# Row sums of the first two CIN layers moved from VectorE reductions to ScalarE accumulating copies, with new semaphores

A Trainium2 kernel in raw Bass, reviewed for correctness before it was run.

## The reference

~~~python
import numpy as np
import jax
import jax.numpy as jnp
def _softmax(x, axis=-1):
    return jax.nn.softmax(x, axis=axis)
def _gelu(x):
    return jax.nn.gelu(x, approximate=True)
def _silu(x):
    return jax.nn.silu(x)
def _sigmoid(x):
    return jax.nn.sigmoid(x)
def _layernorm(x, axis=-1, eps=1e-05):
    m = jnp.mean(x, axis=axis, keepdims=True)
    v = jnp.var(x, axis=axis, keepdims=True)
    return (x - m) / jnp.sqrt(v + eps)
def _scatter_add(tgt, idx, src, axis=0):
    return tgt.at[idx].add(src)
def _segment_sum(src, seg, n):
    return jax.ops.segment_sum(src, seg, n)
kernel_name = 'mk_dlrm_tower_d1_rec_r8_dcca1a'
def setup_inputs(seed: int=0):
    np.random.seed(seed)
    _w = jnp.asarray
    def _rec_inputs():
        import jax
        import jax.numpy as jnp
        _tk = jax.random.key(seed)
        dense_ctx = jax.random.normal(jax.random.fold_in(_tk, 190), (1024, 16), jnp.float32)
        ids = jnp.stack([jax.random.randint(jax.random.fold_in(_tk, 200 + f), (1024,), 0, v, jnp.int32) for f, v in enumerate([12500, 1250, 12500, 125000, 12500, 1250, 1250, 1000, 1000, 1250, 12500, 12500, 125000, 125000, 1250, 12500, 12500, 125000, 1250, 1000, 1000, 125000, 125000, 125000, 125000, 1000, 12500, 125000, 12500, 1250, 125000, 1000])], axis=1)
        tbl_0 = 0.05 * jax.random.normal(jax.random.fold_in(_tk, 500 + 0), (12500, 16), jnp.float32)
        tbl_1 = 0.05 * jax.random.normal(jax.random.fold_in(_tk, 500 + 1), (1250, 16), jnp.float32)
        tbl_2 = 0.05 * jax.random.normal(jax.random.fold_in(_tk, 500 + 2), (12500, 16), jnp.float32)
        tbl_3 = 0.05 * jax.random.normal(jax.random.fold_in(_tk, 500 + 3), (125000, 16), jnp.float32)
        tbl_4 = 0.05 * jax.random.normal(jax.random.fold_in(_tk, 500 + 4), (12500, 16), jnp.float32)
        tbl_5 = 0.05 * jax.random.normal(jax.random.fold_in(_tk, 500 + 5), (1250, 16), jnp.float32)
        tbl_6 = 0.05 * jax.random.normal(jax.random.fold_in(_tk, 500 + 6), (1250, 16), jnp.float32)
        tbl_7 = 0.05 * jax.random.normal(jax.random.fold_in(_tk, 500 + 7), (1000, 16), jnp.float32)
        tbl_8 = 0.05 * jax.random.normal(jax.random.fold_in(_tk, 500 + 8), (1000, 16), jnp.float32)
        tbl_9 = 0.05 * jax.random.normal(jax.random.fold_in(_tk, 500 + 9), (1250, 16), jnp.float32)
        tbl_10 = 0.05 * jax.random.normal(jax.random.fold_in(_tk, 500 + 10), (12500, 16), jnp.float32)
        tbl_11 = 0.05 * jax.random.normal(jax.random.fold_in(_tk, 500 + 11), (12500, 16), jnp.float32)
        tbl_12 = 0.05 * jax.random.normal(jax.random.fold_in(_tk, 500 + 12), (125000, 16), jnp.float32)
        tbl_13 = 0.05 * jax.random.normal(jax.random.fold_in(_tk, 500 + 13), (125000, 16), jnp.float32)
        tbl_14 = 0.05 * jax.random.normal(jax.random.fold_in(_tk, 500 + 14), (1250, 16), jnp.float32)
        tbl_15 = 0.05 * jax.random.normal(jax.random.fold_in(_tk, 500 + 15), (12500, 16), jnp.float32)
        tbl_16 = 0.05 * jax.random.normal(jax.random.fold_in(_tk, 500 + 16), (12500, 16), jnp.float32)
        tbl_17 = 0.05 * jax.random.normal(jax.random.fold_in(_tk, 500 + 17), (125000, 16), jnp.float32)
        tbl_18 = 0.05 * jax.random.normal(jax.random.fold_in(_tk, 500 + 18), (1250, 16), jnp.float32)
        tbl_19 = 0.05 * jax.random.normal(jax.random.fold_in(_tk, 500 + 19), (1000, 16), jnp.float32)
        tbl_20 = 0.05 * jax.random.normal(jax.random.fold_in(_tk, 500 + 20), (1000, 16), jnp.float32)
        tbl_21 = 0.05 * jax.random.normal(jax.random.fold_in(_tk, 500 + 21), (125000, 16), jnp.float32)
        tbl_22 = 0.05 * jax.random.normal(jax.random.fold_in(_tk, 500 + 22), (125000, 16), jnp.float32)
        tbl_23 = 0.05 * jax.random.normal(jax.random.fold_in(_tk, 500 + 23), (125000, 16), jnp.float32)
        tbl_24 = 0.05 * jax.random.normal(jax.random.fold_in(_tk, 500 + 24), (125000, 16), jnp.float32)
        tbl_25 = 0.05 * jax.random.normal(jax.random.fold_in(_tk, 500 + 25), (1000, 16), jnp.float32)
        tbl_26 = 0.05 * jax.random.normal(jax.random.fold_in(_tk, 500 + 26), (12500, 16), jnp.float32)
        tbl_27 = 0.05 * jax.random.normal(jax.random.fold_in(_tk, 500 + 27), (125000, 16), jnp.float32)
        tbl_28 = 0.05 * jax.random.normal(jax.random.fold_in(_tk, 500 + 28), (12500, 16), jnp.float32)
        tbl_29 = 0.05 * jax.random.normal(jax.random.fold_in(_tk, 500 + 29), (1250, 16), jnp.float32)
        tbl_30 = 0.05 * jax.random.normal(jax.random.fold_in(_tk, 500 + 30), (125000, 16), jnp.float32)
        tbl_31 = 0.05 * jax.random.normal(jax.random.fold_in(_tk, 500 + 31), (1000, 16), jnp.float32)
        _rk = jax.random.fold_in(_tk, 7)
        W_top1 = 0.0693375 * jax.random.normal(jax.random.fold_in(_tk, 801), (208, 512), jnp.float32)
        W_top2 = 0.0441942 * jax.random.normal(jax.random.fold_in(_tk, 802), (512, 256), jnp.float32)
        W_top3 = 0.0625 * jax.random.normal(jax.random.fold_in(_tk, 803), (256, 1), jnp.float32)
        b_top1 = jnp.zeros((512,), jnp.float32)
        b_top2 = jnp.zeros((256,), jnp.float32)
        return (dense_ctx, ids, tbl_0, tbl_1, tbl_2, tbl_3, tbl_4, tbl_5, tbl_6, tbl_7, tbl_8, tbl_9, tbl_10, tbl_11, tbl_12, tbl_13, tbl_14, tbl_15, tbl_16, tbl_17, tbl_18, tbl_19, tbl_20, tbl_21, tbl_22, tbl_23, tbl_24, tbl_25, tbl_26, tbl_27, tbl_28, tbl_29, tbl_30, tbl_31, W_top1, b_top1, W_top2, b_top2, W_top3)
    dense_ctx, ids, tbl_0, tbl_1, tbl_2, tbl_3, tbl_4, tbl_5, tbl_6, tbl_7, tbl_8, tbl_9, tbl_10, tbl_11, tbl_12, tbl_13, tbl_14, tbl_15, tbl_16, tbl_17, tbl_18, tbl_19, tbl_20, tbl_21, tbl_22, tbl_23, tbl_24, tbl_25, tbl_26, tbl_27, tbl_28, tbl_29, tbl_30, tbl_31, W_top1, b_top1, W_top2, b_top2, W_top3 = _rec_inputs()
    def _L0_rec_setup():
        import jax, jax.numpy as jnp
        import numpy as np
        B, M, D = (2048, 32, 16)
        LAYERS = [64, 64, 64]
        key = jax.random.key(seed)
        ks = jax.random.split(key, 4)
        inp = {'embeddings': jax.random.normal(ks[0], (B, M, D), dtype=jnp.float32)}
        hk_1 = M
        for i, hk in enumerate(LAYERS):
            scale = (2.0 / (M * hk_1 + hk)) ** 0.5
            inp[f'W{i}'] = jax.random.normal(ks[i + 1], (M, hk_1, hk), dtype=jnp.float32) * scale
            hk_1 = hk
        return inp
    _L0_rec_all = _L0_rec_setup()
    _L0_rec_in = {k: v for k, v in _L0_rec_all.items() if k in ('W0', 'W1', 'W2')}
    del _L0_rec_all
    return {'dense_ctx': dense_ctx, 'ids': ids, 'tbl_0': tbl_0, 'tbl_1': tbl_1, 'tbl_2': tbl_2, 'tbl_3': tbl_3, 'tbl_4': tbl_4, 'tbl_5': tbl_5, 'tbl_6': tbl_6, 'tbl_7': tbl_7, 'tbl_8': tbl_8, 'tbl_9': tbl_9, 'tbl_10': tbl_10, 'tbl_11': tbl_11, 'tbl_12': tbl_12, 'tbl_13': tbl_13, 'tbl_14': tbl_14, 'tbl_15': tbl_15, 'tbl_16': tbl_16, 'tbl_17': tbl_17, 'tbl_18': tbl_18, 'tbl_19': tbl_19, 'tbl_20': tbl_20, 'tbl_21': tbl_21, 'tbl_22': tbl_22, 'tbl_23': tbl_23, 'tbl_24': tbl_24, 'tbl_25': tbl_25, 'tbl_26': tbl_26, 'tbl_27': tbl_27, 'tbl_28': tbl_28, 'tbl_29': tbl_29, 'tbl_30': tbl_30, 'tbl_31': tbl_31, 'W_top1': W_top1, 'b_top1': b_top1, 'W_top2': W_top2, 'b_top2': b_top2, 'W_top3': W_top3, 'L0_rec_W0': _L0_rec_in['W0'], 'L0_rec_W1': _L0_rec_in['W1'], 'L0_rec_W2': _L0_rec_in['W2']}
def reference(dense_ctx, ids, tbl_0, tbl_1, tbl_2, tbl_3, tbl_4, tbl_5, tbl_6, tbl_7, tbl_8, tbl_9, tbl_10, tbl_11, tbl_12, tbl_13, tbl_14, tbl_15, tbl_16, tbl_17, tbl_18, tbl_19, tbl_20, tbl_21, tbl_22, tbl_23, tbl_24, tbl_25, tbl_26, tbl_27, tbl_28, tbl_29, tbl_30, tbl_31, W_top1, b_top1, W_top2, b_top2, W_top3, L0_rec_W0, L0_rec_W1, L0_rec_W2):
    import jax
    import jax.numpy as jnp
    def _L0_rec_ref(embeddings, W0, W1, W2):
        import jax, jax.numpy as jnp
        import numpy as np
        B, M, D = (2048, 32, 16)
        LAYERS = [64, 64, 64]
        x0 = embeddings
        xk = x0
        outs = []
        for W in (W0, W1, W2):
            xk = jax.nn.relu(jnp.einsum('bmd,bhd,mhk->bkd', x0, xk, W))
            outs.append(jnp.sum(xk, axis=2))
        return jnp.concatenate(outs, axis=1)
    e = jnp.stack([tbl_0[ids[:, 0]], tbl_1[ids[:, 1]], tbl_2[ids[:, 2]], tbl_3[ids[:, 3]], tbl_4[ids[:, 4]], tbl_5[ids[:, 5]], tbl_6[ids[:, 6]], tbl_7[ids[:, 7]], tbl_8[ids[:, 8]], tbl_9[ids[:, 9]], tbl_10[ids[:, 10]], tbl_11[ids[:, 11]], tbl_12[ids[:, 12]], tbl_13[ids[:, 13]], tbl_14[ids[:, 14]], tbl_15[ids[:, 15]], tbl_16[ids[:, 16]], tbl_17[ids[:, 17]], tbl_18[ids[:, 18]], tbl_19[ids[:, 19]], tbl_20[ids[:, 20]], tbl_21[ids[:, 21]], tbl_22[ids[:, 22]], tbl_23[ids[:, 23]], tbl_24[ids[:, 24]], tbl_25[ids[:, 25]], tbl_26[ids[:, 26]], tbl_27[ids[:, 27]], tbl_28[ids[:, 28]], tbl_29[ids[:, 29]], tbl_30[ids[:, 30]], tbl_31[ids[:, 31]]], axis=1)
    z = _L0_rec_ref(e, L0_rec_W0, L0_rec_W1, L0_rec_W2)
    z = z.reshape(z.shape[0], -1)
    h = jnp.concatenate([z, dense_ctx], axis=1)
    h = jnp.maximum(h @ W_top1 + b_top1, 0.0)
    h = jnp.maximum(h @ W_top2 + b_top2, 0.0)
    y = h @ W_top3
    return y
_drawn_inputs = setup_inputs
def setup_inputs(seed=0):
    import zlib
    import numpy as np
    out = dict(_drawn_inputs(seed))
    spreads = {'b_top1': (0.0, 2.0), 'b_top2': (0.0, 0.8)}
    factors = {'tbl_0': 8.0,
     'tbl_1': 8.0,
     'tbl_2': 8.0,
     'tbl_3': 8.0,
     'tbl_4': 8.0,
     'tbl_5': 8.0,
     'tbl_6': 8.0,
     'tbl_7': 8.0,
     'tbl_8': 8.0,
     'tbl_9': 8.0,
     'tbl_10': 8.0,
     'tbl_11': 8.0,
     'tbl_12': 8.0,
     'tbl_13': 8.0,
     'tbl_14': 8.0,
     'tbl_15': 8.0,
     'tbl_16': 8.0,
     'tbl_17': 8.0,
     'tbl_18': 8.0,
     'tbl_19': 8.0,
     'tbl_20': 8.0,
     'tbl_21': 8.0,
     'tbl_22': 8.0,
     'tbl_23': 8.0,
     'tbl_24': 8.0,
     'tbl_25': 8.0,
     'tbl_26': 8.0,
     'tbl_27': 8.0,
     'tbl_28': 8.0,
     'tbl_29': 8.0,
     'tbl_30': 8.0,
     'tbl_31': 8.0,
     'L0_rec_W0': 3.626,
     'L0_rec_W1': 8.0,
     'L0_rec_W2': 8.0,
     'dense_ctx': 7.609}
    for name, (base, spread) in spreads.items():
        noise = np.random.default_rng([zlib.crc32(name.encode()), seed]).standard_normal(out[name].shape)
        drawn = base * np.exp(spread * noise) if base else spread * noise
        out[name] = jnp.asarray(drawn.astype(out[name].dtype))
    for name, factor in factors.items():
        out[name] = (out[name] * factor).astype(out[name].dtype)
    return out
~~~

## The kernel before

This version passed the check below.

~~~python
from contextlib import ExitStack
import concourse.bass as bass
from concourse import mybir
F32 = mybir.dt.float32
I32 = mybir.dt.int32
ALU = mybir.AluOpType
ACT = mybir.ActivationFunctionType
AX_X = mybir.AxisListType.X
P = 128
BATCH = 1024
FIELDS = 32
DIM = 16
MAPS = 64
DENSE = 16
HID1, HID2 = 512, 256
ROWS = [12500, 1250, 12500, 125000, 12500, 1250, 1250, 1000, 1000, 1250, 12500, 12500, 125000, 125000, 1250,
        12500, 12500, 125000, 1250, 1000, 1000, 125000, 125000, 125000, 125000, 1000, 12500, 125000, 12500,
        1250, 125000, 1000]
COLS = BATCH * DIM
HALF = 512
PAIR = 2 * HALF
ROWS_OF = [16, 16, 32] + [64] * 15
STEPS = len(ROWS_OF)
FIRST_ROW = [sum(ROWS_OF[:s]) for s in range(STEPS + 1)]
QUART = P // FIELDS
GATHERS_OF = [n // QUART for n in ROWS_OF]
GATHERS = max(GATHERS_OF)
TILES = FIELDS * MAPS // P
SHIFT = [13, 14, 15, 16] + list(range(1, 13))
LOW = 4
GROUP = 2
X0_ROWS = FIELDS + max(SHIFT)
SLOTS = 24
RING = 4
POOL_RING = 4
POOL_OF = {0: (0, 0), 1: (0, 0), 2: (0, 0), STEPS - 2: (5, 4), STEPS - 1: (5, 4)}
POOL_COUNT = [POOL_OF.get(s, (3, 3)) for s in range(STEPS)]
POOL_BEFORE = {0: [], 3: [2, 3, 5], 4: [2, 3, 4, 5], 5: [2, 3, 4, 5, 5]}
GATHERS_AFTER = {1: [1, 1, 8], 2: [1, 1, 4]}
GATHERED_FIRST = 5
AHEAD = {0: (8, 12), 1: (6, 8), 2: (8, 12), 3: (8, 12)}
def columns(s):
    return slice(DIM * FIRST_ROW[s], DIM * FIRST_ROW[s + 1])
def width(s):
    return DIM * ROWS_OF[s]
def half(s):
    return width(s) // 2
def pool_tiles(s, l):
    return list(range(TILES - POOL_COUNT[s][l - 1], TILES)) if l else []
def groups_of(s, l):
    tiles = list(range(TILES - POOL_COUNT[s][l - 1])) if l else list(range(LOW))
    return [tiles[i:i + GROUP] for i in range(0, len(tiles), GROUP)]
STAGES = [(0, 0)] + [x for s in range(STEPS) for x in ((s, 1), (s + 1, 0), (s, 2)) if x[0] < STEPS]
NUMBER = {x: n for n, x in enumerate(STAGES)}
def before(x):
    return sum(len(groups_of(*y)) for y in STAGES[:NUMBER[x]])
def after(x):
    return before(x) + len(groups_of(*x))
def pool_before(x):
    return sum(len(pool_tiles(*y)) for y in STAGES[:NUMBER[x]])
def pool_after(x):
    return pool_before(x) + len(pool_tiles(*x))
LAST = STEPS - 1
CHUNKS = [(0, 6), (6, 10), (10, 14), (14, 17), (17, 18)]
FINAL = len(CHUNKS) - 1
FIRST_A, FIRST_B, SECOND_A, SECOND_B, THIRD = range(5)
PIECES = {}
for c, (_, end) in enumerate(CHUNKS[:FINAL]):
    for piece in (FIRST_A, FIRST_B, SECOND_A, SECOND_B, THIRD):
        PIECES.setdefault(end + min(piece, CHUNKS[c + 1][1] - end - 1), []).append((c, piece))
CHUNK_ROWS = [FIRST_ROW[end] - FIRST_ROW[a] for a, end in CHUNKS]
CHUNK_B = max(CHUNK_ROWS)
def runs(c):
    a, end = CHUNKS[c]
    cuts = [a] + [s for s in range(a + 1, end) if ROWS_OF[s] != ROWS_OF[s - 1]] + [end]
    return list(zip(cuts, cuts[1:]))
def inputs_after(c):
    return sum(2 * 3 * len(runs(i)) for i in range(c + 1)) - (2 if c == FINAL else 0)
H1_TILES, H2_TILES = HID1 // P, HID2 // P
SIGNALS_OF_CHUNK = 5
PIECES_OF_CHUNK = H1_TILES + H2_TILES + 1
def taken_before(s):
    return sum(2 if piece in (FIRST_A, FIRST_B) else 1 for i in range(s) for _, piece in PIECES.get(i, []))
def summed2_after(s):
    return FIRST_ROW[min(s + 1, LAST)] // 2 + (1 if s == LAST else 0)
def copies_after(s, l):
    return 4 * sum(1 for i in range(s + 1) if pool_tiles(i, l + 1))
def slot(s, j):
    return (TILES * s + j) % SLOTS
def cin_tower_kernel(nc, table, ids, id_offset, dense_t, w0_a, w0_b, w0_sq, w1, w2,
                     wt1_a, wt1_b, bt1, wt2, bt2, wt3, x0_rows, out):
    with ExitStack() as ctx:
        def sb(name, shape, dt=F32):
            return ctx.enter_context(nc.sbuf_tensor(name, shape, dt))
        def psum(name, shape):
            return ctx.enter_context(nc.psum_tensor(name, shape, F32))
        def sem(name):
            return ctx.enter_context(nc.semaphore(name))
        ids_sb = sb("ids_sb", [P, BATCH // QUART], I32)
        off_sb = sb("off_sb", [P, 1], I32)
        row_sb = sb("row_sb", [P, BATCH // QUART], I32)
        emb = sb("emb", [P, 2, GATHERS * DIM])
        w0s_sb = sb("w0s_sb", [P, LOW, MAPS])
        wsq_sb = sb("wsq_sb", [P, MAPS])
        w1_sb = sb("w1_sb", [P, TILES, MAPS])
        w2_sb = sb("w2_sb", [P, TILES, MAPS])
        x0g = sb("x0g", [P, PAIR])
        x0bc = sb("x0bc", [P, SLOTS, PAIR])
        prod = sb("prod", [P, RING, GROUP, PAIR])
        squares = sb("squares", [P, PAIR])
        pool_prod = sb("pool_prod", [P, POOL_RING, PAIR])
        x1_sb = sb("x1_sb", [P, PAIR])
        x2_sb = sb("x2_sb", [P, PAIR])
        relu = sb("relu", [P, 3, HALF])
        z = sb("z", [P, 3, BATCH // 2])
        zt_a = sb("zt_a", [P, CHUNK_B])
        zt_b = sb("zt_b", [MAPS + DENSE, BATCH])
        wt1a_sb = sb("wt1a_sb", [P, HID1])
        wt1b_sb = sb("wt1b_sb", [MAPS + DENSE, HID1])
        wt2_sb = sb("wt2_sb", [P, H1_TILES, HID2])
        h1 = sb("h1", [P, H1_TILES, CHUNK_B])
        h2 = sb("h2", [P, H2_TILES, CHUNK_B])
        y_sb = sb("y_sb", [1, CHUNK_B])
        wt3_sb = sb("wt3_sb", [P, HID2 // P])
        bt1_sb = sb("bt1_sb", [P, HID1 // P])
        bt2_sb = sb("bt2_sb", [P, HID2 // P])
        w0a_in = pool_prod[:, 0, 0:LOW * MAPS].rearrange("p (t k) -> p t k", k=MAPS)
        w0b_in = pool_prod[:, 1, 0:LOW * MAPS].rearrange("p (t k) -> p t k", k=MAPS)
        wsq_in = pool_prod[:, 2, 0:MAPS]
        y_ps = [psum(f"y{i}_ps", [P, HALF]) for i in range(2)]
        x1_ps = psum("x1_ps", [P, 2, HALF])
        x2_ps = psum("x2_ps", [P, 2, HALF])
        x0g_ps = psum("x0g_ps", [P, 2, HALF])
        final_ps = [x0g_ps[:, 0, :], x0g_ps[:, 1, :], x1_ps[:, 0, :], x1_ps[:, 1, :]]
        ids_in = sem("ids_in")
        weights_in = sem("weights_in")
        mlp_in = sem("mlp_in")
        rows_done = sem("rows_done")
        gathered = [sem(f"gathered{i}") for i in range(2)]
        scratch_out = [sem(f"scratch_out{i}") for i in range(2)]
        x0g_in = sem("x0g_in")
        bc_in = [[sem(f"bc_in{i}_{g}") for g in range(TILES // GROUP)] for i in range(2)]
        w0_ready = sem("w0_ready")
        x0g_placed = sem("x0g_placed")
        squared = sem("squared")
        squares_used = sem("squares_used")
        products = sem("products")
        products_used = sem("products_used")
        pool_products = sem("pool_products")
        pool_products_used = sem("pool_products_used")
        spread_done = [sem(f"spread{l}_done") for l in range(2)]
        copied = [sem(f"copied{l}") for l in range(2)]
        relu_done = [sem(f"relu{l}_done") for l in range(3)]
        summed = [sem(f"summed{l}") for l in range(3)]
        zt_ready = sem("zt_ready")
        zt_last = sem("zt_last")
        mlp_mm = sem("mlp_mm")
        mlp_act = sem("mlp_act")
        stored = sem("stored")
        def y_bank(x):
            return y_ps[NUMBER[x] % 2]
        block = ctx.enter_context(nc.Block())
        @block.sync
        def _(sp):
            def store_rows(s):
                turn, cols = s % 2, columns(s)
                sp.wait_ge(gathered[turn], 16 * sum(GATHERS_OF[turn:s + 1:2]))
                for a, b in ((0, FIELDS), (FIELDS, X0_ROWS)):
                    sp.dma_start(x0_rows[a:b, cols].rearrange("f (q c) -> f q c", q=QUART),
                                 emb[0:QUART * (b - a), turn, 0:DIM * GATHERS_OF[s]]).then_inc(scratch_out[turn], 16)
            def load_x0g(s):
                sp.wait_ge(scratch_out[s % 2], 32 * (s // 2 + 1))
                if s > 0:
                    sp.wait_ge(x0g_placed, s)
                    sp.wait_ge(squared, s)
                rows = bass.AP(x0_rows.tensor, DIM * FIRST_ROW[s],
                               [[COLS, FIELDS], [QUART * COLS, QUART], [1, width(s)]])
                sp.dma_start(x0g[:, 0:width(s)], rows).then_inc(x0g_in, 16)
            def wait_free(k):
                s, j = divmod(k, TILES)
                if j in pool_tiles(s, 2):
                    sp.wait_ge(pool_products, pool_before((s, 2)) + pool_tiles(s, 2).index(j) + 1)
                else:
                    sp.wait_ge(products, before((s, 2)) + j // GROUP + 1)
            def load_tiles(s):
                store_at, load_at = AHEAD.get(s, (TILES, TILES))
                for j in range(TILES + 1):
                    if s + 1 < STEPS:
                        if j == store_at:
                            store_rows(s + 1)
                        if j == load_at:
                            load_x0g(s + 1)
                    if j == TILES:
                        break
                    k = TILES * s + j
                    if k >= SLOTS:
                        wait_free(k - SLOTS)
                    rows = x0_rows[SHIFT[j]:SHIFT[j] + FIELDS, columns(s)].unsqueeze(1).to_broadcast(
                        [FIELDS, QUART, width(s)])
                    sp.dma_start(x0bc[:, slot(s, j), 0:width(s)], rows).then_inc(bc_in[s % 2][j // GROUP], 16)
            sp.dma_start(ids_sb[:], ids).then_inc(ids_in, 16)
            sp.dma_start(off_sb[:], id_offset).then_inc(ids_in, 16)
            for dst, src in ((w0a_in, w0_a), (w0b_in, w0_b), (wsq_in, w0_sq), (w1_sb[:], w1), (w2_sb[:], w2)):
                sp.dma_start(dst, src).then_inc(weights_in, 16)
            store_rows(0)
            load_x0g(0)
            for s in range(STEPS):
                load_tiles(s)
                if s == 3:
                    for dst, src in ((wt1a_sb[:], wt1_a), (wt1b_sb[:], wt1_b), (wt2_sb[:], wt2), (wt3_sb[:], wt3),
                                     (bt1_sb[:], bt1), (bt2_sb[:], bt2), (zt_b[MAPS:, :], dense_t)):
                        sp.dma_start(dst, src).then_inc(mlp_in, 16)
            sp.wait_ge(stored, 16 * len(CHUNKS))
        @block.gpsimd
        def _(pool):
            def gather(s, a, b):
                turn = s % 2
                if a == 0 and s >= 2:
                    pool.wait_ge(scratch_out[turn], 32 * (s // 2))
                for n in range(a, b):
                    at = FIRST_ROW[s] // QUART + n
                    pool.indirect_dma_start(emb[:, turn, DIM * n:DIM * (n + 1)], None, table,
                                            bass.IndirectOffsetOnAxis(row_sb[:, at:at + 1], 0)
                                            ).then_inc(gathered[turn], 16)
            def layer(s, l, x):
                if not pool_tiles(s, l):
                    return
                gathers = GATHERS_AFTER[l]
                done = 0 if l == 1 else sum(GATHERS_AFTER[1])
                pool.wait_ge(copied[l - 1], copies_after(s, l - 1))
                for k, j in enumerate(pool_tiles(s, l)):
                    pool.wait_ge(bc_in[s % 2][j // GROUP], 32 * (s // 2 + 1))
                    n = pool_before((s, l)) + k
                    if n >= POOL_RING:
                        pool.wait_ge(pool_products_used, n - POOL_RING + 1)
                    pool.tensor_tensor(pool_prod[:, n % POOL_RING, 0:width(s)], x0bc[:, slot(s, j), 0:width(s)],
                                       x[:, 0:width(s)], ALU.mult).then_inc(pool_products, 1)
                    if GATHERED_FIRST <= s + 2 < STEPS:
                        gather(s + 2, done, done + gathers[k])
                        done += gathers[k]
            pool.wait_ge(ids_in, 32)
            for cols in (slice(0, GATHERS_OF[0]), slice(GATHERS_OF[0], BATCH // QUART)):
                pool.tensor_tensor(row_sb[:, cols], ids_sb[:, cols],
                                   off_sb[:].to_broadcast([P, cols.stop - cols.start]), ALU.add).then_inc(rows_done, 1)
            pool.wait_ge(rows_done, 1)
            gather(0, 0, GATHERS_OF[0])
            pool.wait_ge(rows_done, 2)
            for s in range(1, GATHERED_FIRST):
                gather(s, 0, GATHERS_OF[s])
            pool.wait_ge(w0_ready, 2)
            for s in range(STEPS):
                layer(s, 1, x1_sb)
                layer(s, 2, x2_sb)
        @block.vector
        def _(dve):
            def product(s, n, group, x, h=None):
                if n >= RING and h != 1:
                    dve.wait_ge(products_used, n - RING + 1)
                at, count = slot(s, group[0]), len(group)
                halves = slice(0, 2) if h is None else slice(h, h + 1)
                out, left = (t.rearrange("p t (h c) -> p t h c", h=2)[:, :, halves, :]
                             for t in (prod[:, n % RING, 0:count, 0:width(s)], x0bc[:, at:at + count, 0:width(s)]))
                right = x[:, halves, 0:half(s)].unsqueeze(1).to_broadcast(list(left.shape))
                made = dve.tensor_tensor(out, left, right, ALU.mult)
                if h != 0:
                    made.then_inc(products, 1)
            def layer0(s):
                dve.wait_ge(x0g_placed, s + 1)
                for g, group in enumerate(groups_of(s, 0)):
                    dve.wait_ge(bc_in[s % 2][g], 32 * (s // 2 + 1))
                    product(s, before((s, 0)) + g, group, x0g_ps)
            def layer(s, l, x):
                for g, group in enumerate(groups_of(s, l)):
                    if l == 1:
                        dve.wait_ge(bc_in[s % 2][g], 32 * (s // 2 + 1))
                    n = before((s, l)) + g
                    if g == 0:
                        for h in range(2):
                            dve.wait_ge(spread_done[l - 1], 4 * s + 2 * h + 2)
                            product(s, n, group, x, h)
                    else:
                        product(s, n, group, x)
            def sums(s, l):
                if l == 2:
                    dve.wait_ge(relu_done[2], summed2_after(LAST))
                else:
                    dve.wait_ge(relu_done[l], s + 1)
                dve.tensor_reduce(z[:, l, FIRST_ROW[s] // 2:FIRST_ROW[s + 1] // 2],
                                  relu[:, l, 0:half(s)].rearrange("p (b d) -> p b d", d=DIM), AX_X,
                                  ALU.add).then_inc(summed[l], 1)
            def last_input():
                dve.wait_ge(summed[2], 1)
                for h in range(2):
                    rows = ROWS_OF[LAST] // 2
                    at = FIRST_ROW[LAST] + rows * h
                    dve.tensor_copy(zt_b[0:MAPS, at:at + rows],
                                    z[MAPS * h:MAPS * (h + 1), 2, FIRST_ROW[LAST] // 2:]).then_inc(zt_last, 1)
            dve.wait_ge(weights_in, 16 * 5)
            dve.tensor_tensor(w0s_sb[:], w0a_in, w0b_in, ALU.add).then_inc(w0_ready, 1)
            dve.tensor_scalar(wsq_sb[:], wsq_in, 1.0 / QUART, None, ALU.mult).then_inc(w0_ready, 1)
            layer0(0)
            for s in range(STEPS):
                layer(s, 1, x1_ps)
                if s < LAST:
                    layer0(s + 1)
                sums(s, 0)
                layer(s, 2, x2_ps)
                sums(s, 1)
            sums(LAST, 2)
            last_input()
        @block.scalar
        def _(act):
            def place_x0g(s):
                act.wait_ge(x0g_in, 16 * (s + 1))
                if s > 0:
                    act.wait_ge(products, after((s - 1, 0)))
                taken = taken_before(s - 1)
                if taken > 0:
                    act.wait_ge(mlp_act, taken)
                act.activation(x0g_ps[:, :, 0:half(s)], x0g[:, 0:width(s)].rearrange("p (h c) -> p h c", h=2),
                               ACT.Copy).then_inc(x0g_placed, 1)
            def square(s):
                if s > 0:
                    act.wait_ge(squares_used, s)
                act.activation(squares[:, 0:width(s)], x0g[:, 0:width(s)], ACT.Square).then_inc(squared, 1)
            def finish(s, l, x=None, x_sb=None):
                ps = y_bank((s, l))
                act.wait_ge(products_used, after((s, l)))
                if x is not None:
                    for h in range(2):
                        for copy in range(2):
                            act.activation(x[MAPS * copy:MAPS * (copy + 1), h, 0:half(s)],
                                           ps[MAPS * h:MAPS * (h + 1), 0:half(s)], ACT.Relu
                                           ).then_inc(spread_done[l], 1)
                if l == 2 and s < LAST:
                    for b in range(ROWS_OF[s] // 2):
                        cols, at = slice(DIM * b, DIM * (b + 1)), FIRST_ROW[s] // 2 + b
                        act.activation(relu[:, l, cols], ps[:, cols], ACT.Relu,
                                       accum_out=z[:, l, at:at + 1]).then_inc(relu_done[l], 1)
                    return
                if s > 0 and l < 2:
                    act.wait_ge(summed[l], s)
                act.activation(relu[:, l, 0:half(s)], ps[:, 0:half(s)], ACT.Relu).then_inc(relu_done[l], 1)
                if x is not None and pool_tiles(s, l + 1):
                    act.wait_ge(relu_done[l], s + 1)
                    for h in range(2):
                        for copy in range(2):
                            act.activation(x_sb[MAPS * copy:MAPS * (copy + 1), half(s) * h:half(s) * (h + 1)],
                                           relu[MAPS * h:MAPS * (h + 1), l, 0:half(s)], ACT.Copy
                                           ).then_inc(copied[l], 1)
            def mlp_input(c, layers):
                first = FIRST_ROW[CHUNKS[c][0]]
                for l in layers:
                    if l == 2:
                        act.wait_ge(relu_done[2], summed2_after(CHUNKS[c][1] - 1))
                    else:
                        act.wait_ge(summed[l], CHUNKS[c][1])
                    for a, end in runs(c):
                        rows = slice(FIRST_ROW[a], FIRST_ROW[end])
                        dst = zt_b[0:MAPS, rows] if l == 2 else (
                            zt_a[MAPS * l:MAPS * (l + 1), rows.start - first:rows.stop - first])
                        dst = dst.rearrange("p (s h b) -> p s h b", s=end - a, h=2)
                        for h in range(2):
                            src = z[MAPS * h:MAPS * (h + 1), l, rows.start // 2:rows.stop // 2]
                            act.activation(dst[:, :, h, :], src.rearrange("p (s b) -> p s b", s=end - a),
                                           ACT.Copy).then_inc(zt_ready, 1)
            def hidden1(c, j, signal, ps):
                act.wait_ge(mlp_mm, SIGNALS_OF_CHUNK * c + signal)
                act.activation(h1[:, j, 0:CHUNK_ROWS[c]], ps, ACT.Relu, bias=bt1_sb[:, j:j + 1]).then_inc(mlp_act, 1)
            def hidden2(c, j, signal, ps):
                act.wait_ge(mlp_mm, SIGNALS_OF_CHUNK * c + signal)
                act.activation(h2[:, j, 0:CHUNK_ROWS[c]], ps, ACT.Relu, bias=bt2_sb[:, j:j + 1]).then_inc(mlp_act, 1)
            def output(c, signal, ps):
                n, first = CHUNK_ROWS[c], FIRST_ROW[CHUNKS[c][0]]
                act.wait_ge(mlp_mm, SIGNALS_OF_CHUNK * c + signal)
                if c > 0:
                    act.wait_ge(stored, 16 * c)
                act.activation(y_sb[:, 0:n], ps, ACT.Copy).then_inc(mlp_act, 1)
                act.wait_ge(mlp_act, PIECES_OF_CHUNK * (c + 1))
                act.dma_start(out[first:first + n, :].rearrange("b o -> o b"), y_sb[:, 0:n]).then_inc(stored, 16)
            def take(c, piece):
                n = CHUNK_ROWS[c]
                if piece in (FIRST_A, FIRST_B):
                    for j in range(2):
                        hidden1(c, 2 * piece + j, piece + 1, x0g_ps[:, piece, CHUNK_B * j:CHUNK_B * j + n])
                elif piece in (SECOND_A, SECOND_B):
                    j = piece - SECOND_A
                    hidden2(c, j, piece + 1, x0g_ps[:, j, 0:n])
                else:
                    output(c, piece + 1, x0g_ps[0:1, 1, 0:n])
            def last_chunk():
                n = CHUNK_ROWS[FINAL]
                for j in range(H1_TILES):
                    hidden1(FINAL, j, j + 1, final_ps[j][:, 0:n])
                for j in range(H2_TILES):
                    hidden2(FINAL, j, H1_TILES + j + 1, final_ps[j][:, 0:n])
                output(FINAL, H1_TILES + H2_TILES + 1, final_ps[2][0:1, 0:n])
            place_x0g(0)
            square(0)
            finish(0, 0, x1_ps, x1_sb)
            for s in range(STEPS):
                for c, piece in PIECES.get(s, []):
                    if piece == FIRST_A:
                        mlp_input(c, range(3))
                if s < LAST:
                    place_x0g(s + 1)
                    square(s + 1)
                finish(s, 1, x2_ps, x2_sb)
                if s < LAST:
                    finish(s + 1, 0, x1_ps, x1_sb)
                for c, piece in PIECES.get(s, []):
                    take(c, piece)
                if s == LAST:
                    mlp_input(FINAL, range(2))
                finish(s, 2)
            last_chunk()
        @block.tensor
        def _(pe):
            def contract(s, ps, w, moving, first, final):
                for h in range(2):
                    made = pe.matmul(ps[MAPS * h:MAPS * (h + 1), 0:half(s)], w,
                                     moving[:, half(s) * h:half(s) * (h + 1)], start=first, stop=final)
                return made
            def wait_bank(x):
                n = NUMBER[x]
                if n >= 2:
                    s, l = STAGES[n - 2]
                    pe.wait_ge(relu_done[l], summed2_after(s) if l == 2 else s + 1)
            def layer0(s):
                wait_bank((s, 0))
                ps = y_bank((s, 0))
                pe.wait_ge(squared, s + 1)
                contract(s, ps, wsq_sb[:], squares[:], True, False).then_inc(squares_used, 1)
                groups = groups_of(s, 0)
                for g, group in enumerate(groups):
                    n = before((s, 0)) + g
                    pe.wait_ge(products, n + 1)
                    for i, t in enumerate(group):
                        made = contract(s, ps, w0s_sb[:, t, :], prod[:, n % RING, i, :], False, t == LOW - 1)
                    made.then_inc(products_used, 1)
            def layer(s, l, w, between={}):
                wait_bank((s, l))
                ps = y_bank((s, l))
                groups, tiles = groups_of(s, l), pool_tiles(s, l)
                for g, group in enumerate(groups):
                    for c, piece in between.get(g, []):
                        mlp(c, piece)
                    for k, t in enumerate(tiles):
                        if POOL_BEFORE[len(tiles)][k] == g:
                            n = pool_before((s, l)) + k
                            pe.wait_ge(pool_products, n + 1)
                            contract(s, ps, w[:, t, :], pool_prod[:, n % POOL_RING, :], False,
                                     False).then_inc(pool_products_used, 1)
                    n = before((s, l)) + g
                    pe.wait_ge(products, n + 1)
                    last = g == len(groups) - 1
                    for i, t in enumerate(group):
                        made = contract(s, ps, w[:, t, :], prod[:, n % RING, i, :], g == i == 0,
                                        last and i == len(group) - 1)
                    made.then_inc(products_used, 1)
            def mlp(c, piece):
                n, first = CHUNK_ROWS[c], FIRST_ROW[CHUNKS[c][0]]
                if piece in (FIRST_A, FIRST_B):
                    if piece == FIRST_A:
                        pe.wait_ge(zt_ready, inputs_after(c))
                        if c > 0:
                            pe.wait_ge(mlp_act, PIECES_OF_CHUNK * c)
                    for j in range(2):
                        ps = x0g_ps[:, piece, CHUNK_B * j:CHUNK_B * j + n]
                        out_f = slice(P * (2 * piece + j), P * (2 * piece + j + 1))
                        pe.matmul(ps, wt1a_sb[:, out_f], zt_a[:, 0:n], start=True, stop=False)
                        made = pe.matmul(ps, wt1b_sb[:, out_f], zt_b[:, first:first + n], start=False, stop=True)
                elif piece in (SECOND_A, SECOND_B):
                    j = piece - SECOND_A
                    pe.wait_ge(mlp_act, PIECES_OF_CHUNK * c + H1_TILES)
                    for k in range(H1_TILES):
                        made = pe.matmul(x0g_ps[:, j, 0:n], wt2_sb[:, k, P * j:P * (j + 1)],
                                         h1[:, k, 0:n], start=k == 0, stop=k == H1_TILES - 1)
                else:
                    pe.wait_ge(mlp_act, PIECES_OF_CHUNK * c + H1_TILES + H2_TILES)
                    for k in range(H2_TILES):
                        made = pe.matmul(x0g_ps[0:1, 1, 0:n], wt3_sb[:, k:k + 1], h2[:, k, 0:n], start=k == 0,
                                         stop=k == H2_TILES - 1)
                made.then_inc(mlp_mm, 1)
            def last_chunk():
                n, b = ROWS_OF[LAST], slice(FIRST_ROW[LAST], BATCH)
                pe.wait_ge(zt_ready, inputs_after(FINAL))
                pe.wait_ge(mlp_act, PIECES_OF_CHUNK * FINAL)
                for j in range(H1_TILES):
                    pe.matmul(final_ps[j][:, 0:n], wt1a_sb[:, P * j:P * (j + 1)], zt_a[:, 0:n], start=True, stop=False)
                pe.wait_ge(zt_last, 2)
                for j in range(H1_TILES):
                    pe.matmul(final_ps[j][:, 0:n], wt1b_sb[:, P * j:P * (j + 1)], zt_b[:, b], start=False,
                              stop=True).then_inc(mlp_mm, 1)
                pe.wait_ge(mlp_act, PIECES_OF_CHUNK * FINAL + H1_TILES)
                for j in range(H2_TILES):
                    for k in range(H1_TILES):
                        made = pe.matmul(final_ps[j][:, 0:n], wt2_sb[:, k, P * j:P * (j + 1)], h1[:, k, 0:n],
                                         start=k == 0, stop=k == H1_TILES - 1)
                    made.then_inc(mlp_mm, 1)
                pe.wait_ge(mlp_act, PIECES_OF_CHUNK * FINAL + H1_TILES + H2_TILES)
                for k in range(H2_TILES):
                    made = pe.matmul(final_ps[2][0:1, 0:n], wt3_sb[:, k:k + 1], h2[:, k, 0:n], start=k == 0,
                                     stop=k == H2_TILES - 1)
                made.then_inc(mlp_mm, 1)
            pe.wait_ge(weights_in, 16 * 5)
            pe.wait_ge(w0_ready, 2)
            layer0(0)
            for s in range(STEPS):
                layer(s, 1, w1_sb)
                if s < LAST:
                    layer0(s + 1)
                between = {}
                for c, piece in PIECES.get(s, []):
                    if c == piece == 0:
                        pe.wait_ge(mlp_in, 16 * 7)
                    if piece == THIRD:
                        between.setdefault(4, []).append((c, piece))
                    elif piece in (SECOND_A, SECOND_B) and (c, FIRST_B) in PIECES[s]:
                        between.setdefault(2, []).append((c, piece))
                    else:
                        mlp(c, piece)
                layer(s, 2, w2_sb, between)
            last_chunk()
def kernel(**inputs):
    import numpy as np
    import concourse.bacc as bacc
    from concourse.bass_utils import run_bass_kernel_spmd
    get = {k: np.asarray(v) for k, v in inputs.items()}
    w0 = get["L0_rec_W0"]
    p = np.arange(P)[:, None]
    left = (p // QUART + np.array(SHIFT)[None, :]) % FIELDS
    maps = np.broadcast_to(p % MAPS, left.shape)
    right = np.broadcast_to((p // QUART + QUART * (p % QUART)) % FIELDS, left.shape)
    low, other = left[:, :LOW], right[:, :LOW]
    twice = (low - other) % FIELDS == FIELDS // 2
    offsets = np.concatenate([[0], np.cumsum(ROWS)[:-1]]).astype(np.int32)
    arrays = {
        "table": np.concatenate([get[f"tbl_{f}"] for f in range(FIELDS)], axis=0),
        "ids": np.concatenate([get["ids"].T[:, FIRST_ROW[s]:FIRST_ROW[s + 1]].reshape(P, -1) for s in range(STEPS)],
                              axis=1),
        "id_offset": np.repeat(offsets, QUART)[:, None],
        "dense_t": get["dense_ctx"].T,
        "w0_a": w0[low, other],
        "w0_b": np.where(twice[:, :, None], np.zeros_like(w0[0, 0]), w0[other, low]),
        "w0_sq": w0[right[:, 0], right[:, 0]],
        "w1": get["L0_rec_W1"][left, maps],
        "w2": get["L0_rec_W2"][left, maps],
        "wt1_a": get["W_top1"][0:P],
        "wt1_b": get["W_top1"][P:],
        "bt1": get["b_top1"].reshape(HID1 // P, P).T,
        "wt2": get["W_top2"].reshape(HID1 // P, P, HID2).transpose(1, 0, 2),
        "bt2": get["b_top2"].reshape(HID2 // P, P).T,
        "wt3": get["W_top3"].reshape(HID2 // P, P).T,
    }
    arrays = {k: np.ascontiguousarray(a) for k, a in arrays.items()}
    nc = bacc.Bacc("TRN2", target_bir_lowering=False, num_devices=1)
    args = [nc.dram_tensor(k, a.shape, mybir.dt.from_np(a.dtype), kind="ExternalInput").ap()
            for k, a in arrays.items()]
    x0_rows = nc.dram_tensor("x0_rows", [X0_ROWS, COLS], F32, kind="Internal").ap()
    out = nc.dram_tensor("out", [BATCH, 1], F32, kind="ExternalOutput").ap()
    cin_tower_kernel(nc, *args, x0_rows, out)
    r = run_bass_kernel_spmd(nc, [arrays], core_ids=[0])
    return r.results[0]["out"]
~~~

## The change

The change takes the per-row sums of layers 0 and 1 off VectorE, which already carries most of the products. ScalarE now copies each row's 16 columns of `relu` into a throwaway buffer `spare` and lets `accum_out` drop the sum straight into `z`, the way layer 2 already does from PSUM. VectorE keeps only the reductions of the last step's layers 1 and 2. The `summed` semaphores are replaced by `act_summed`, which counts rows, and `last_summed`, which serves the two remaining reductions.

~~~diff
--- before.py
+++ after.py
@@ -111,8 +111,9 @@
         pool_prod = sb("pool_prod", [P, POOL_RING, PAIR])
         x1_sb = sb("x1_sb", [P, PAIR])
         x2_sb = sb("x2_sb", [P, PAIR])
         relu = sb("relu", [P, 3, HALF])
+        spare = sb("spare", [P, HALF])
         z = sb("z", [P, 3, BATCH // 2])
         zt_a = sb("zt_a", [P, CHUNK_B])
         zt_b = sb("zt_b", [MAPS + DENSE, BATCH])
         wt1a_sb = sb("wt1a_sb", [P, HID1])
@@ -150,9 +151,10 @@
         pool_products_used = sem("pool_products_used")
         spread_done = [sem(f"spread{l}_done") for l in range(2)]
         copied = [sem(f"copied{l}") for l in range(2)]
         relu_done = [sem(f"relu{l}_done") for l in range(3)]
-        summed = [sem(f"summed{l}") for l in range(3)]
+        act_summed = [sem(f"act_summed{l}") for l in range(2)]
+        last_summed = [sem(f"last_summed{l}") for l in (1, 2)]
         zt_ready = sem("zt_ready")
         zt_last = sem("zt_last")
         mlp_mm = sem("mlp_mm")
         mlp_act = sem("mlp_act")
@@ -279,18 +281,15 @@
                             dve.wait_ge(spread_done[l - 1], 4 * s + 2 * h + 2)
                             product(s, n, group, x, h)
                     else:
                         product(s, n, group, x)
-            def sums(s, l):
-                if l == 2:
-                    dve.wait_ge(relu_done[2], summed2_after(LAST))
-                else:
-                    dve.wait_ge(relu_done[l], s + 1)
-                dve.tensor_reduce(z[:, l, FIRST_ROW[s] // 2:FIRST_ROW[s + 1] // 2],
-                                  relu[:, l, 0:half(s)].rearrange("p (b d) -> p b d", d=DIM), AX_X,
-                                  ALU.add).then_inc(summed[l], 1)
+            def last_sums(l):
+                dve.wait_ge(relu_done[l], summed2_after(LAST) if l == 2 else STEPS)
+                dve.tensor_reduce(z[:, l, FIRST_ROW[LAST] // 2:],
+                                  relu[:, l, 0:half(LAST)].rearrange("p (b d) -> p b d", d=DIM), AX_X,
+                                  ALU.add).then_inc(last_summed[l - 1], 1)
             def last_input():
-                dve.wait_ge(summed[2], 1)
+                dve.wait_ge(last_summed[1], 1)
                 for h in range(2):
                     rows = ROWS_OF[LAST] // 2
                     at = FIRST_ROW[LAST] + rows * h
                     dve.tensor_copy(zt_b[0:MAPS, at:at + rows],
@@ -302,12 +301,11 @@
             for s in range(STEPS):
                 layer(s, 1, x1_ps)
                 if s < LAST:
                     layer0(s + 1)
-                sums(s, 0)
                 layer(s, 2, x2_ps)
-                sums(s, 1)
-            sums(LAST, 2)
+            last_sums(1)
+            last_sums(2)
             last_input()
         @block.scalar
         def _(act):
             def place_x0g(s):
@@ -338,24 +336,35 @@
                         act.activation(relu[:, l, cols], ps[:, cols], ACT.Relu,
                                        accum_out=z[:, l, at:at + 1]).then_inc(relu_done[l], 1)
                     return
                 if s > 0 and l < 2:
-                    act.wait_ge(summed[l], s)
+                    act.wait_ge(act_summed[l], FIRST_ROW[s] // 2)
                 act.activation(relu[:, l, 0:half(s)], ps[:, 0:half(s)], ACT.Relu).then_inc(relu_done[l], 1)
                 if x is not None and pool_tiles(s, l + 1):
                     act.wait_ge(relu_done[l], s + 1)
                     for h in range(2):
                         for copy in range(2):
                             act.activation(x_sb[MAPS * copy:MAPS * (copy + 1), half(s) * h:half(s) * (h + 1)],
                                            relu[MAPS * h:MAPS * (h + 1), l, 0:half(s)], ACT.Copy
                                            ).then_inc(copied[l], 1)
+            def sums(s, l):
+                act.wait_ge(relu_done[l], s + 1)
+                if l == 1 or s > 0:
+                    act.wait_ge(act_summed[1 - l], FIRST_ROW[s + l] // 2)
+                for b in range(ROWS_OF[s] // 2):
+                    cols, at = slice(DIM * b, DIM * (b + 1)), FIRST_ROW[s] // 2 + b
+                    act.activation(spare[:, cols], relu[:, l, cols], ACT.Copy,
+                                   accum_out=z[:, l, at:at + 1]).then_inc(act_summed[l], 1)
             def mlp_input(c, layers):
                 first = FIRST_ROW[CHUNKS[c][0]]
                 for l in layers:
                     if l == 2:
                         act.wait_ge(relu_done[2], summed2_after(CHUNKS[c][1] - 1))
                     else:
-                        act.wait_ge(summed[l], CHUNKS[c][1])
+                        end = CHUNKS[c][1]
+                        act.wait_ge(act_summed[l], FIRST_ROW[min(end, LAST + 1 - l)] // 2)
+                        if l == 1 and end > LAST:
+                            act.wait_ge(last_summed[0], 1)
                     for a, end in runs(c):
                         rows = slice(FIRST_ROW[a], FIRST_ROW[end])
                         dst = zt_b[0:MAPS, rows] if l == 2 else (
                             zt_a[MAPS * l:MAPS * (l + 1), rows.start - first:rows.stop - first])
@@ -397,8 +406,9 @@
                 output(FINAL, H1_TILES + H2_TILES + 1, final_ps[2][0:1, 0:n])
             place_x0g(0)
             square(0)
             finish(0, 0, x1_ps, x1_sb)
+            sums(0, 0)
             for s in range(STEPS):
                 for c, piece in PIECES.get(s, []):
                     if piece == FIRST_A:
                         mlp_input(c, range(3))
@@ -409,9 +419,12 @@
                 if s < LAST:
                     finish(s + 1, 0, x1_ps, x1_sb)
                 for c, piece in PIECES.get(s, []):
                     take(c, piece)
-                if s == LAST:
+                if s < LAST:
+                    sums(s, 1)
+                    sums(s + 1, 0)
+                else:
                     mlp_input(FINAL, range(2))
                 finish(s, 2)
             last_chunk()
         @block.tensor
~~~

## The check

The check is the build for the chip, then a run in the instruction-level simulator with its race detector on. The run must end, and the outputs must be finite and agree with the reference within bounds. The ways it can end:

A. it passes
B. a data race: two accesses to the same memory (SBUF, PSUM or DRAM) that nothing orders, a PSUM bank conflict among them
C. a semaphore race: a wait that different increments can meet, or an increment or clear that is not ordered with a wait and can change what the wait sees
D. deadlock or hang: instructions wait on each other for ever, whether the build finds the cycle, the simulator stops, or the run times out
E. NaN or inf turns up in an output or on the way
F. wrong values: finite, but they differ from the reference by more than the check allows
G. a read of memory that was never written or still holds another tile's data, or an access out of bounds
H. the build refuses the kernel: no space, an operand or instruction that the hardware rules do not allow, or a check of the builder such as low-precision accumulation
I. the chip stops the program with an error

## The review, before the run

**`relu` between write and sum.** `finish(s, l)` writes it and `sums(s, l)` reads it on the same engine. `act.wait_ge(relu_done[l], s + 1)` orders the read. The next write, in `finish(s+1, l)`, waits for `act_summed[l] >= FIRST_ROW[s+1] // 2`. That is exactly the total after `sums(s, l)`, at `ROWS_OF[i] // 2` increments per step. ScalarE's order is `finish(0,0)`, `sums(0,0)`, then per step `finish(s,1)`, `finish(s+1,0)`, `sums(s,1)`, `sums(s+1,0)`, `finish(s,2)`. Each such wait therefore names increments already issued earlier in the same stream, so it cannot hang.

**`spare`.** Both layers write it, so write-after-write is the main new hazard.
- Within one `sums` the columns are disjoint.
- `sums(s,1)` waits for `act_summed[0] >= FIRST_ROW[s+1] // 2`, all of `sums(s,0)`.
- `sums(s,0)` for `s > 0` waits for `act_summed[1] >= FIRST_ROW[s] // 2`, all of `sums(s-1,1)`.
- At the start, `sums(0,1)` needs 8 and `sums(0,0)` gives 8. `sums(1,0)` needs 8 from `sums(0,1)`. The chain alternates without a gap.

**Totals.** `act_summed[0]` ends at 512, because `sums(17,0)` runs in trip 16. `act_summed[1]` ends at 480, because step 17's layer 1 is left to VectorE.
- `mlp_input` for chunk 3 (`end` = 17) waits for 480 and 480.
- The final chunk (`end` = 18) waits for 512 and, through `min(end, LAST + 1 - l)`, for 480, plus `last_summed[0] >= 1`.
- `end` is overwritten by `for a, end in runs(c)`, but it is set again at each `l` before use.

**`z`.** ScalarE writes columns 0–511 of layer 0 and 0–479 of layers 1 and 2. VectorE writes 480–511 of layers 1 and 2. Nothing overlaps. Readers wait on the matching counter. `last_summed[l - 1]` maps layer 1 to index 0 and layer 2 to index 1, as both waits expect.

**End of kernel.** ScalarE stops in `mlp_input(FINAL, range(2))` until VectorE has done `last_sums(1)`, after `layer(17, 2)`.
- That layer needs `spread_done[1]` and `copied[1]` from `finish(17,1)`, already issued.
- It also needs TensorE, which interleaves chunk 3's pieces. ScalarE takes those before `mlp_input(FINAL)`.
- The old code waited at the same point. `last_sums(2)` needs 481 (480 + 1), and `finish(17,2)` supplies the last increment.

**Ordering the removed VectorE waits may have lent.**
- `x1_ps` and `x2_ps` are rewritten after `products_used >= after(...)`, which follows VectorE's earlier reads.
- `x1_sb` and `x2_sb` rest on the same wait, since TensorE consumes the Pool products before those later groups.
- `x0g_ps` rests on `products` and `mlp_act`.
- The `y_ps` banks rest on `relu_done`, still incremented after the last bank read.
- `zt_a` reuse rests on `mlp_mm`, through the `hidden1` waits.
- None of these used `summed`.

**Values.** The columns `DIM * b` are the same grouping as the old `p (b d)` reduction. Without any initialisation of `z`, `accum_out` already worked for layer 2, so it overwrites. Sums stay fp32. No reference to the deleted `summed` is left.

**Space.** This deserves the least trust. Adding every SBUF tensor gives about 212,260 bytes per partition with `spare`: 98,304 for `x0bc`, 32,768 for `prod`, 16,384 for `pool_prod`, and the rest. The Trainium skill's SBUF page puts the usable size at about 208 KiB, or 212,992 bytes. Roughly 700 bytes remain. Rounding the four tiny tensors up to 32 bytes and a few framework constants still fit.

A smaller doubt is whether `ACT.Copy` takes `accum_out`. The ScalarE page gives the accumulator output as part of ACTIVATE generally, and Relu already uses it here.

Chances: A 89%, B 3%, C 1%, D 1%, E 0.5%, F 1%, G 0.5%, H 4%, I 0%.

Forecast: A

## The result

The version passed the check.

## An earlier try

An earlier version of this change deadlocked:

~~~text
DeadlockException: Deadlock detected!
simulate(): machine quiescent with 18 timeline(s) still parked — deadlock:
  core 0 I-138: parked on SemWait { wait: SyncWait { sync_type: semaphore, id: 129, ant_name: Some("products"), wait_mode: sem_ge_imm, wait_value: Some(31), wait_reg: None }, receive_overhead_ns: 0 }
  core 0 I-1927: parked on SemWait { wait: SyncWait { sync_type: semaphore, id: 130, ant_name: Some("products_used"), wait_mode: sem_ge_imm, wait_value: Some(21), wait_reg: None }, receive_overhead_ns: 7 }
  core 0 I-1929: parked on DeviceAcquire { device: Engine { engine: DVE, component: WAIT_STAGE }, role: OTHER, parts: DeviceParts { mask: 65535, mode: 0 } }
  core 0 I-2754: parked on SemWait { wait: SyncWait { sync_type: semaphore, id: 140, ant_name: Some("act_summed0"), wait_mode: sem_ge_imm, wait_value: Some(8), wait_reg: None }, receive_overhead_ns: 8 }
  core 0 I-2755: parked on DeviceAcquire { device: Engine { engine: Activation, component: WAIT_STAGE }, role: OTHER, parts: DeviceParts { mask: 65535, mode: 0 } }
  core 0 I-2756: parked on DeviceAcquire { device: Engine { engine: Activation, component: WAIT_STAGE }, role: OTHER, parts: DeviceParts { mask: 65535, mode: 0 } }
[cut]
~~~

From that version to this one:

~~~diff
--- before.py
+++ after.py
@@ -347,6 +347,9 @@
                                            relu[MAPS * h:MAPS * (h + 1), l, 0:half(s)], ACT.Copy
                                            ).then_inc(copied[l], 1)
             def sums(s, l):
+                act.wait_ge(relu_done[l], s + 1)
+                if l == 1 or s > 0:
+                    act.wait_ge(act_summed[1 - l], FIRST_ROW[s + l] // 2)
                 for b in range(ROWS_OF[s] // 2):
                     cols, at = slice(DIM * b, DIM * (b + 1)), FIRST_ROW[s] // 2 + b
                     act.activation(spare[:, cols], relu[:, l, cols], ACT.Copy,
@@ -404,6 +407,7 @@
             place_x0g(0)
             square(0)
             finish(0, 0, x1_ps, x1_sb)
+            sums(0, 0)
             for s in range(STEPS):
                 for c, piece in PIECES.get(s, []):
                     if piece == FIRST_A:
@@ -417,8 +421,6 @@
                 for c, piece in PIECES.get(s, []):
                     take(c, piece)
                 if s < LAST:
-                    if s == 0:
-                        sums(0, 0)
                     sums(s, 1)
                     sums(s + 1, 0)
                 else:
~~~

## Why

**Order of the sums on ScalarE.** This is the place an earlier try decides. There, `sums(0, 0)` stood inside trip 0 under `if s == 0:`. In code order, trip 0 ran `finish(0, 1)`, then `finish(1, 0)`, and only then `sums(0, 0)`.

The waiter, `act.wait_ge(act_summed[l], FIRST_ROW[s] // 2)` in `finish(1, 0)`, asks for 16 // 2 = 8. The holder of those 8 increments came later in the same in-order stream. The tool names `act_summed0` with `wait_value: Some(8)`. In that version no other wait on the semaphore asks for 8.

The other parked values fit. `finish` posts `spread_done` before that wait, so VectorE could enter layer (1, 1). Its groups are numbers 20 to 27, after 2 + 8 + 2 + 8 earlier ones. `products_used` 21 is the ring wait of group 24, which needs group 20 consumed.

By the code, TensorE is held before group 20. `wait_bank((1, 1))` needs `relu_done[0]` at 2, which `finish(1, 0)` posts after the stuck wait. TensorE's line is not among those printed. `products` 31 matches `wait_free` for the first tile of layer (1, 2), whose groups start at 30.

Now `sums(0, 0)` follows `finish(0, 0, x1_ps, x1_sb)` before the loop. For later steps, `sums(s, 1)` and `sums(s + 1, 0)` come near the end of each trip but the last, ahead of the next trip's `finish` calls for layers 1 and 0. Each such wait names increments already issued.

**`relu`.** `act.wait_ge(relu_done[l], s + 1)` puts the sums after the write. The wait in `finish` on `act_summed` puts the next write after the sums.

**`spare`.** Both layers write the same columns. `act.wait_ge(act_summed[1 - l], FIRST_ROW[s + l] // 2)` alternates them: `sums(0, 1)` waits for 8 from `sums(0, 0)`, and `sums(1, 0)` waits for 8 from `sums(0, 1)`. For layer 1 the wait repeats an earlier one: `finish(s + 1, 0)`, before it in the same trip, already waits for the same count of `act_summed[0]`. For layer 0 it is the only wait in the stream that puts `sums(s, 0)` after `sums(s - 1, 1)`.

**Split of the last step.** `act_summed[0]` ends at 512. `act_summed[1]` ends at 480, because layer 1 of step 17 is reduced by `last_sums(1)` on VectorE. `FIRST_ROW[min(end, LAST + 1 - l)] // 2` asks for 512 and 480. Without the `min`, layer 1 would ask for 512, which never comes, and ScalarE would hang (not run). VectorE's part of layer 1 in `z` is covered by `act.wait_ge(last_summed[0], 1)`, and its part of layer 2 by `dve.wait_ge(last_summed[1], 1)` in `last_input`.

**End of kernel.** ScalarE waits in `mlp_input(FINAL, range(2))` for `last_sums(1)`, which follows `layer(17, 2)` on VectorE. That layer needs the spread from `finish(17, 1)` and TensorE's progress through chunk 3's pieces. ScalarE has issued `finish(17, 1)` and taken those pieces by then. `last_sums(2)` needs 480 + 1, and `finish(17, 2)` gives the last one; ScalarE reaches it after waiting for `last_sums(1)`, which VectorE runs before `last_sums(2)`.

**Values and space.** `accum_out` with `ACT.Copy` over `DIM * b` columns gives the same row groups as the old reduction. The pass shows that the instruction is accepted and that the sums agree within the bounds. It also shows that the extra 2,048 bytes per partition of `spare` fit.

**What is not settled.** The two waits at the top of `sums` arrived together with the move of `sums(0, 0)`. The earlier try stopped before reaching any `sums`, so no run shows whether the race detector would have objected without those waits. The printed list of parked timelines is cut. No timing is shown, so whether ScalarE has room for the work is open.

## On a chip

The simulator pass does not show that the chip's `accum_out` starts afresh on every one of the back-to-back `ACT.Copy` instructions; the Trainium skill's ScalarE activation tables page reports the accumulator measured on trn2, but not this sequence. The Trainium skill's VectorE page reports that a ScalarE accumulator output used as the next op's `scale` operand with no semaphore between is read stale on trn2; here the code puts `act_summed` waits before `mlp_input` reads the ScalarE sums of layers 0 and 1 from `z`. Speed on the chip rests on nothing shown.

## The review in hindsight

The review was right, and the deciding step is its first one. It wrote out the order of ScalarE's `finish` and `sums` calls, with `sums(0,0)` ahead of the loop, and concluded that each wait "names increments already issued earlier in the same stream, so it cannot hang." That is exactly the property the earlier try lacked: the same wait with the same value of 8 stood before its only source.

It then closed `spare` with numbers for both directions of the alternation and checked the uneven totals of 512 and 480 against `min(end, LAST + 1 - l)`. Its two remaining doubts, the room in SBUF and `accum_out` on `ACT.Copy`, were reasonable ones that only the build and the run could close. Its byte count of 212,260 agrees with the declared shapes.

No real flaw shows in the steps. It rested `spare` on the `act_summed` waits in `sums` without noting that the one for layer 1 repeats the wait in `finish(s + 1, 0)`; no run isolates any of these waits.

## What to carry to other kernels

When work moves from another engine onto the engine that waits for it, write out that engine's instruction order and check that every wait on its own semaphore comes after the increments it names; the first trip is where the earlier try failed. When a counter changes unit, here from steps to rows, recompute every wait and the final total, above all where the last trip is handled elsewhere. A buffer whose contents nobody reads still has writers, so check what orders them.
